# Start-up of the recurrent encoder: early token steps through their own buffer, later full token conversion, and wider packed digit pairs in the first round

A Trainium2 kernel in raw Bass, reviewed for correctness before it was run.

## The reference

~~~python
import numpy as np
import jax
import jax.numpy as jnp
def _softmax(x, axis=-1):
    return jax.nn.softmax(x, axis=axis)
def _gelu(x):
    return jax.nn.gelu(x, approximate=True)
def _silu(x):
    return jax.nn.silu(x)
def _sigmoid(x):
    return jax.nn.sigmoid(x)
def _layernorm(x, axis=-1, eps=1e-05):
    m = jnp.mean(x, axis=axis, keepdims=True)
    v = jnp.var(x, axis=axis, keepdims=True)
    return (x - m) / jnp.sqrt(v + eps)
def _scatter_add(tgt, idx, src, axis=0):
    return tgt.at[idx].add(src)
def _segment_sum(src, seg, n):
    return jax.ops.segment_sum(src, seg, n)
kernel_name = 'mk_rec_standalone_d1_rec_r8_b161b8'
def setup_inputs(seed: int=0):
    np.random.seed(seed)
    _w = jnp.asarray
    def _rec_inputs():
        import jax
        import jax.numpy as jnp
        _rk = jax.random.key(seed)
        r_goby_idx = jax.random.randint(jax.random.fold_in(_rk, 1), (2048,), 0, 100, jnp.int32)
        r_is_indel = jax.random.randint(jax.random.fold_in(_rk, 2), (2048,), 0, 2, jnp.int32)
        r_matches_ref = jax.random.randint(jax.random.fold_in(_rk, 3), (2048,), 0, 2, jnp.int32)
        r_from_seq = jax.random.randint(jax.random.fold_in(_rk, 4), (2048, 64), 0, 85, jnp.int32)
        r_to_seq = jax.random.randint(jax.random.fold_in(_rk, 5), (2048, 64), 0, 85, jnp.int32)
        r_count_fwd = jax.random.randint(jax.random.fold_in(_rk, 6), (2048,), 28, 99994, jnp.int32)
        r_count_rev = jax.random.randint(jax.random.fold_in(_rk, 7), (2048,), 22, 12498, jnp.int32)
        r_nwf_numbers = jax.random.randint(jax.random.fold_in(_rk, 8), (11, 2048, 32), 0, 100, jnp.int32)
        r_nwf_freqs = jax.random.randint(jax.random.fold_in(_rk, 9), (11, 2048, 32), 0, 1000, jnp.int32)
        return (r_goby_idx, r_is_indel, r_matches_ref, r_from_seq, r_to_seq, r_count_fwd, r_count_rev, r_nwf_numbers, r_nwf_freqs)
    r_goby_idx, r_is_indel, r_matches_ref, r_from_seq, r_to_seq, r_count_fwd, r_count_rev, r_nwf_numbers, r_nwf_freqs = _rec_inputs()
    def _L0_rec_setup():
        import jax, jax.numpy as jnp
        import numpy as np
        B = 512
        LS = 64
        LN = 32
        FM = [0, 0, 1, 1, 2, 2, 3, 3, 4, 5, 5]
        def lstm_last(x, Wx, Wh, b):
            Bs, H = (x.shape[0], Wh.shape[0])
            def step(carry, xt):
                h, c = carry
                g = xt @ Wx + h @ Wh + b
                i, f, gg, o = jnp.split(g, 4, axis=-1)
                c = jax.nn.sigmoid(f) * c + jax.nn.sigmoid(i) * jnp.tanh(gg)
                h = jax.nn.sigmoid(o) * jnp.tanh(c)
                return ((h, c), None)
            init = (jnp.zeros((Bs, H), x.dtype), jnp.zeros((Bs, H), x.dtype))
            (h, _), _ = jax.lax.scan(step, init, jnp.swapaxes(x, 0, 1))
            return h
        key = jax.random.key(seed)
        ks = jax.random.split(key, 24)
        s = 0.1
        inp = {}
        inp['goby_idx'] = jax.random.randint(ks[0], (B,), 0, 100)
        inp['is_indel'] = jax.random.randint(ks[1], (B,), 0, 2)
        inp['matches_ref'] = jax.random.randint(ks[2], (B,), 0, 2)
        inp['from_seq'] = jax.random.randint(ks[3], (B, LS), 0, 85)
        inp['to_seq'] = jax.random.randint(ks[4], (B, LS), 0, 85)
        inp['count_fwd'] = jax.random.randint(ks[5], (B,), 0, 12500)
        inp['count_rev'] = jax.random.randint(ks[6], (B,), 0, 12500)
        inp['nwf_numbers'] = jax.random.randint(ks[7], (11, B, LN), 0, 100)
        inp['nwf_freqs'] = jax.random.randint(ks[8], (11, B, LN), 0, 1000)
        inp['goby_emb'] = jax.random.normal(ks[9], (100, 4)) * s
        inp['bool_emb'] = jax.random.normal(ks[10], (2, 2)) * s
        inp['count_emb'] = jax.random.normal(ks[11], (12500, 5)) * s
        inp['base_emb'] = jax.random.normal(ks[12], (85, 6)) * s
        inp['seq_Wx'] = jax.random.normal(ks[13], (6, 256)) * s
        inp['seq_Wh'] = jax.random.normal(ks[14], (64, 256)) * s
        inp['seq_b'] = jnp.zeros((256,))
        inp['nwf_num_emb'] = jax.random.normal(ks[15], (6, 1000, 4)) * s
        inp['nwf_freq_emb'] = jax.random.normal(ks[16], (6, 1000, 4)) * s
        inp['nwf_Wx'] = jax.random.normal(ks[17], (6, 8, 32)) * s
        inp['nwf_Wh'] = jax.random.normal(ks[18], (6, 8, 32)) * s
        inp['nwf_b'] = jnp.zeros((6, 32))
        inp['reduce_W'] = jax.random.normal(ks[19], (234, 64)) * s
        inp['reduce_b'] = jnp.zeros((64,))
        return inp
    _L0_rec_all = _L0_rec_setup()
    _L0_rec_in = {k: v for k, v in _L0_rec_all.items() if k in ('goby_emb', 'bool_emb', 'count_emb', 'base_emb', 'seq_Wx', 'seq_Wh', 'seq_b', 'nwf_num_emb', 'nwf_freq_emb', 'nwf_Wx', 'nwf_Wh', 'nwf_b', 'reduce_W', 'reduce_b')}
    del _L0_rec_all
    return {'r_goby_idx': r_goby_idx, 'r_is_indel': r_is_indel, 'r_matches_ref': r_matches_ref, 'r_from_seq': r_from_seq, 'r_to_seq': r_to_seq, 'r_count_fwd': r_count_fwd, 'r_count_rev': r_count_rev, 'r_nwf_numbers': r_nwf_numbers, 'r_nwf_freqs': r_nwf_freqs, 'L0_rec_goby_emb': _L0_rec_in['goby_emb'], 'L0_rec_bool_emb': _L0_rec_in['bool_emb'], 'L0_rec_count_emb': _L0_rec_in['count_emb'], 'L0_rec_base_emb': _L0_rec_in['base_emb'], 'L0_rec_seq_Wx': _L0_rec_in['seq_Wx'], 'L0_rec_seq_Wh': _L0_rec_in['seq_Wh'], 'L0_rec_seq_b': _L0_rec_in['seq_b'], 'L0_rec_nwf_num_emb': _L0_rec_in['nwf_num_emb'], 'L0_rec_nwf_freq_emb': _L0_rec_in['nwf_freq_emb'], 'L0_rec_nwf_Wx': _L0_rec_in['nwf_Wx'], 'L0_rec_nwf_Wh': _L0_rec_in['nwf_Wh'], 'L0_rec_nwf_b': _L0_rec_in['nwf_b'], 'L0_rec_reduce_W': _L0_rec_in['reduce_W'], 'L0_rec_reduce_b': _L0_rec_in['reduce_b']}
def reference(r_goby_idx, r_is_indel, r_matches_ref, r_from_seq, r_to_seq, r_count_fwd, r_count_rev, r_nwf_numbers, r_nwf_freqs, L0_rec_goby_emb, L0_rec_bool_emb, L0_rec_count_emb, L0_rec_base_emb, L0_rec_seq_Wx, L0_rec_seq_Wh, L0_rec_seq_b, L0_rec_nwf_num_emb, L0_rec_nwf_freq_emb, L0_rec_nwf_Wx, L0_rec_nwf_Wh, L0_rec_nwf_b, L0_rec_reduce_W, L0_rec_reduce_b):
    import jax
    import jax.numpy as jnp
    def _L0_rec_ref(goby_emb, bool_emb, count_emb, base_emb, seq_Wx, seq_Wh, seq_b, nwf_num_emb, nwf_freq_emb, nwf_Wx, nwf_Wh, nwf_b, reduce_W, reduce_b, goby_idx, is_indel, matches_ref, from_seq, to_seq, count_fwd, count_rev, nwf_numbers, nwf_freqs):
        import jax, jax.numpy as jnp
        import numpy as np
        B = 512
        LS = 64
        LN = 32
        FM = [0, 0, 1, 1, 2, 2, 3, 3, 4, 5, 5]
        def lstm_last(x, Wx, Wh, b):
            Bs, H = (x.shape[0], Wh.shape[0])
            def step(carry, xt):
                h, c = carry
                g = xt @ Wx + h @ Wh + b
                i, f, gg, o = jnp.split(g, 4, axis=-1)
                c = jax.nn.sigmoid(f) * c + jax.nn.sigmoid(i) * jnp.tanh(gg)
                h = jax.nn.sigmoid(o) * jnp.tanh(c)
                return ((h, c), None)
            init = (jnp.zeros((Bs, H), x.dtype), jnp.zeros((Bs, H), x.dtype))
            (h, _), _ = jax.lax.scan(step, init, jnp.swapaxes(x, 0, 1))
            return h
        fm = jnp.array(FM)
        m_from = lstm_last(base_emb[from_seq], seq_Wx, seq_Wh, seq_b)
        m_to = lstm_last(base_emb[to_seq], seq_Wx, seq_Wh, seq_b)
        def enc(ne, fe, Wx, Wh, b, nums, fr):
            x = jnp.concatenate([ne[nums], fe[fr]], axis=-1)
            return lstm_last(x, Wx, Wh, b)
        nwf = jax.vmap(enc)(nwf_num_emb[fm], nwf_freq_emb[fm], nwf_Wx[fm], nwf_Wh[fm], nwf_b[fm], nwf_numbers, nwf_freqs)
        nwf = jnp.swapaxes(nwf, 0, 1).reshape(goby_idx.shape[0], 11 * 8)
        feats = jnp.concatenate([goby_emb[goby_idx], bool_emb[is_indel], bool_emb[matches_ref], m_from, m_to, count_emb[count_fwd], count_emb[count_rev], nwf], axis=-1)
        return jax.nn.relu(feats @ reduce_W + reduce_b)
    y = _L0_rec_ref(L0_rec_goby_emb, L0_rec_bool_emb, L0_rec_count_emb, L0_rec_base_emb, L0_rec_seq_Wx, L0_rec_seq_Wh, L0_rec_seq_b, L0_rec_nwf_num_emb, L0_rec_nwf_freq_emb, L0_rec_nwf_Wx, L0_rec_nwf_Wh, L0_rec_nwf_b, L0_rec_reduce_W, L0_rec_reduce_b, r_goby_idx, r_is_indel, r_matches_ref, r_from_seq, r_to_seq, r_count_fwd, r_count_rev, r_nwf_numbers, r_nwf_freqs)
    return y
_drawn_inputs = setup_inputs
def setup_inputs(seed=0):
    import zlib
    import numpy as np
    out = dict(_drawn_inputs(seed))
    spreads = {'L0_rec_seq_b': (0.0, 0.1), 'L0_rec_nwf_b': (0.0, 0.1), 'L0_rec_reduce_b': (0.0, 0.1)}
    factors = {}
    for name, (base, spread) in spreads.items():
        noise = np.random.default_rng([zlib.crc32(name.encode()), seed]).standard_normal(out[name].shape)
        drawn = base * np.exp(spread * noise) if base else spread * noise
        out[name] = jnp.asarray(drawn.astype(out[name].dtype))
    for name, factor in factors.items():
        out[name] = (out[name] * factor).astype(out[name].dtype)
    return out
~~~

## The kernel before

This version passed the check below.

Parts that the change does not touch are left out, as marked.

~~~python
from contextlib import ExitStack
from itertools import zip_longest
import numpy as np
import concourse.bass as bass
from concourse import mybir
F32 = mybir.dt.float32
BF16 = mybir.dt.bfloat16
I32 = mybir.dt.int32
I16 = mybir.dt.int16
U8 = mybir.dt.uint8
ALU = mybir.AluOpType
ACT = mybir.ActivationFunctionType
P = 128
B = 2048
SLOTS = B // P
LANES = P
SEQ_T, NWF_T = 64, 32
TOK_ROWS = 96
SEQ_H, SEQ_E, VOCAB = 64, 6, 85
NWF_H, NWF_E, NWF_ROWS = 8, 8, 1000
FEATURES = 11
COLS = FEATURES * LANES
SETS = [(0, 2), (2, 2), (4, 2), (6, 2), (8, 1), (9, 2)]
NSETS = len(SETS)
OUT = 64
CH = 512
CELLS = []
for _r in range(NWF_T):
    CELLS += [("seq", 2 * _r, 0), ("seq", 2 * _r, 1)]
    if _r:
        CELLS.append(("nwf", _r - 1, 1))
    CELLS += [("seq", 2 * _r + 1, 0), ("seq", 2 * _r + 1, 1), ("nwf", _r, 0)]
CELLS.append(("nwf", NWF_T - 1, 1))
NCELLS = len(CELLS)
NUMBER = {x: n for n, x in enumerate(CELLS)}
PARTS = [((0, 512, ((0, 0, 256), (1, 256, 256))), (512, 512, ((2, 0, 256), (3, 256, 256)))),
         ((1152, 256, ((5, 0, 256),)), (1024, 128, ((4, 0, 128),)))]
GATES = [(2, ACT.Tanh), (0, ACT.Sigmoid), (1, ACT.Sigmoid), (3, ACT.Sigmoid)]
FORGET = 2
PAIRS = []
for _m in (0, 4, 1, 2, 3, 5):
    if SETS[_m][1] == 2:
        PAIRS += [[(_ty, _m, (0, 1)), (_ty, _m, (2, 3))] for _ty in range(2)]
    else:
        PAIRS.append([(_ty, _m, (0, 1, 2, 3)) for _ty in range(2)])
NPAIRS = len(PAIRS)
ALL_PAIRS = NPAIRS * NWF_T
SET_LAST = [max(j for j, pair in enumerate(PAIRS) if pair[0][1] == m) for m in range(NSETS)]
SHARE = 2 * FEATURES * B // P
PAIRS_AT = [[] for _ in CELLS]
SETS_AT = [[] for _ in CELLS]
for _r in range(NWF_T):
    _j = NPAIRS * _r
    _share = [2, 2, 2, 3, 2] if _r == 0 else [2, 2, 1, 2, 2, 2]
    _first = NUMBER["seq", 2 * _r, 0]
    for _k, _n in enumerate(_share):
        PAIRS_AT[_first + _k] = list(range(_j, _j + _n))
        _j += _n
        SETS_AT[_first + _k + 1] += [(_r, m) for m in range(NSETS)
                                     if _j - _n <= NPAIRS * _r + SET_LAST[m] < _j]
FIRST_ROUNDS = 1
ROUND_AT = {(0, 3)[_r - 1] if _r < 3 else NUMBER["nwf", _r - 2, 0]: _r for _r in range(FIRST_ROUNDS, NWF_T)}
PACKED = (0, 1, 6)
ROUND_AWAY = 3.0 * 2 ** 30
AHEAD, X_RING = 2, 3
LOW_RING, HIGH_RING, HOT_RING, KEPT_RING = 4, 5, 2, 4
def later_seq(n):
    kind, step, k = CELLS[n]
    s = 2 * step + k + AHEAD
    return s if kind == "seq" and s < 2 * SEQ_T else None
LAST = NCELLS - 1
FIRST_NWF = NUMBER["nwf", 0, 0]
LAST_SEQ = NUMBER["seq", SEQ_T - 1, 1]
USES = [("sx", _s) for _s in range(AHEAD)]
for _n in range(NCELLS):
    _x = [("x", _r, _m) for _r, _m in SETS_AT[_n]]
    if CELLS[_n][0] == "seq":
        USES += [("gate", _n, 0), *_x, ("gate", _n, 1)]
        if later_seq(_n) is not None:
            USES.append(("sx", later_seq(_n)))
        USES.append(("gate", _n, 3))
    else:
        USES += [*_x, ("gate", _n, 0), ("gate", _n, 1), ("gate", _n, 3)]
    if _n == LAST_SEQ + 1:
        USES.append(("small",))
USES.append("dense")
USE = {x: n for n, x in enumerate(USES)}
LOW_BASE, LOW_BITS = 128.0, 0x4300
X_ROWS = 9 * SEQ_E
C_ID, C_RED, C_DIAG, C_LOW, C_HIGH, C_SEQ, C_XP, C_SLOT, C_QUARTER, C_LOWER, C_UPPER, C_ALL = 0, 128, 192, 256, 257, 258, 259, 262, 266, 270, 271, 272
def at_least(eng, sem, value):
    if value > 0:
        eng.wait_ge(sem, value)
def build(nc, few, tokens, indices, goby_emb, bool_emb, count_emb, tables, seq_x_w, seq_h_w, rows, bias, rest_rows,
          seq_rows, dense_rows, consts, out):
    ctx = ExitStack()
    with ctx:
        def sb(name, shape, dt, stack=ctx):
            return stack.enter_context(nc.sbuf_tensor(name, shape, dt))
        def sem(name):
            return ctx.enter_context(nc.semaphore(name))
        low_dram = nc.dram_tensor("low_digits", [NWF_T, NPAIRS, 4, 2, CH], BF16, kind="Internal").ap()
        high_dram = nc.dram_tensor("high_digits", [NWF_T, NPAIRS, 4, 2, CH], U8, kind="Internal").ap()
        byte_dram = nc.dram_tensor("low_bytes", [NWF_T, NPAIRS, 4 * CH * 2], U8, kind="Internal").ap()
        tok_dram = nc.dram_tensor("seq_tokens", [SEQ_T, SLOTS // 2, 2, 2, LANES], BF16, kind="Internal").ap()
        cst = sb("cst", [P, C_ALL], F32)
        seq_wh = sb("seq_wh", [P, 4, SEQ_H], F32)
        seq_wx = sb("seq_wx", [P, 4, SEQ_H], BF16)
        seq_out_w = sb("seq_out_w", [P, OUT], F32)
        nwf_w = sb("nwf_w", [P, 2, NSETS, 4, 64], F32)
        nwf_bias = sb("nwf_bias", [P, NSETS, 4], F32)
        tab = sb("tab", [P, 3, 2 * NSETS, 32], BF16)
        seq_tab = sb("seq_tab", [P, 64], BF16)
        rest_w = sb("rest_w", [P, OUT], F32)
        small_w = sb("small_w", [P, 4, OUT], F32)
        small_rows = sb("small_rows", [P, SLOTS, 32], F32)
        few_idx = sb("few_idx", [P, 5, SLOTS], I32)
        nwf_rows = sb("nwf_rows", [P, 2, NSETS * 4, 8], F32)
        def gather_small(pool, places):
            for n, s in places:
                table = (goby_emb, bool_emb, bool_emb, count_emb, count_emb)[n]
                at, width = ((0, 4), (4, 2), (6, 2), (8, 5), (13, 5))[n]
                nc.gpsimd.indirect_dma_start(
                    out=small_rows[:, s, at:at + width], out_offset=None, in_=table,
                    in_offset=bass.IndirectOffsetOnAxis(ap=few_idx[:, n, s:s + 1], axis=0)).then_inc(s_gather, 16)
        SMALL = [(n, s) for n in range(5) for s in range(SLOTS)]
        FIRST_GATHER = 12
# ... lines 128 to 133 left out
        seq_x = sb("seq_x", [P, X_RING, 2, CH], BF16)
        tok = sb("tok", [TOK_ROWS, 2, 4 * CH], BF16)
        seq_hot = sb("seq_hot", [TOK_ROWS, 2, 4 * CH], BF16)
        low = sb("low", [P, LOW_RING, 2, 4 * CH], BF16)
        high = sb("high", [P, HIGH_RING, 2, CH], U8)
        hot = sb("hot", [P, HOT_RING, 4, 2, CH], BF16)
        kept = sb("kept", [P, KEPT_RING, 2, CH], F32)
        gates = {g: sb(f"gate{g}", [P, 2, 2 * CH], F32) for g in (0, 1, 3)}
        ig = sb("ig", [P, 2 * CH], F32)
        tanh_c = sb("tanh_c", [P, 2 * CH], F32)
        raw = sb("raw", [P, 2, SHARE], I32)
        near = sb("near", [P, SHARE], I16)
        wrap = sb("wrap", [P, SHARE], I16)
        low_of = sb("low_of", [P, 2, SHARE], BF16)
        bytes_of = sb("bytes_of", [P, 2, SHARE], U8)
        high_of = sb("high_of", [P, 2, SHARE], U8)
        W = SEQ_T * 2 * B // P
        tok_raw = gates[0][:, :, :].rearrange("p a c -> p (a c)").bitcast(I32)
        tok_near = gates[1][:, 0, :].bitcast(I16)
        tok_wrap = gates[1][:, 1, :].bitcast(I16)
        tok_of = gates[3][:, 0, :].bitcast(BF16)
        spare = kept[:, :, :, :].rearrange("p a b c -> p (a b c)")
        NT, XB = 2 * NSETS + 1, 4 * SEQ_H
        room = [0]
        def part_of(words):
            room[0] += words
            return spare[:, room[0] - words:room[0]]
        def by_table(flat):
            return flat.rearrange("p (n d) -> p n d", n=NT)
        tab_f, tab_r = by_table(part_of(NT * 32)), by_table(part_of(NT * 32))
        tab_p = part_of(3 * NT * 16).bitcast(BF16).rearrange("p (j n d) -> p j n d", j=3, n=NT)
        xb_f, xb_r, xb_s, xb_t = (part_of(XB) for _ in range(4))
        xb_p = part_of(3 * XB // 2).bitcast(BF16).rearrange("p (j c) -> p j c", j=3)
        few_in = sb("few_in", [P, 5, SLOTS], I32)
        few_f = sb("few_f", [P, 5, SLOTS], F32)
        end = low[:, :, :, :].rearrange("p a b c -> p (a b c)").bitcast(F32)
        y_at = 4 * LANES
        rows_at = y_at + SLOTS * OUT
        dense_at = rows_at + FEATURES * OUT
        small = end[:, 0:y_at]
        y = end[:, y_at:rows_at].rearrange("b (s o) -> b s o", s=SLOTS)
        dense_row = end[:, rows_at:dense_at].rearrange("p (f o) -> p f o", f=FEATURES)
        dense_w = end[:, dense_at:dense_at + 4 * FEATURES * OUT].rearrange("p (f s o) -> p f s o", f=FEATURES, s=4)
        ab = [ctx.enter_context(nc.psum_tensor(f"ab{n}", [P, 2, CH], F32)) for n in range(2)]
        f_ps = ctx.enter_context(nc.psum_tensor("f_ps", [P, 2, CH], F32))
        e_ps = ctx.enter_context(nc.psum_tensor("e_ps", [P, 2, CH], F32))
        s_few = sem("s_few")
        s_tokens = sem("s_tokens")
        s_cst = sem("s_cst")
        s_tables = sem("s_tables")
        s_x_w = sem("s_x_w")
        s_h_w = sem("s_h_w")
        s_rows = sem("s_rows")
        s_bias = sem("s_bias")
        s_late = sem("s_late")
        s_chain = sem("s_chain")
        s_few_idx = sem("s_few_idx")
        s_small_set = sem("s_small_set")
        tokens_made = sem("tokens_made")
        tokens_stored = sem("tokens_stored")
        raw_here = [sem(f"raw_here{n}") for n in range(2)]
        digits_made = sem("digits_made")
        digits_stored = [sem(f"digits_stored{n}") for n in range(2)]
        s_gather = sem("s_gather")
        tok_here = [sem(f"tok_here{n}") for n in range(2)]
        seq_hot_ready = sem("seq_hot_ready")
        ab_ready = sem("ab_ready")
        ab_done = sem("ab_done")
# ... lines 202 to 225 left out
        def flat(bank):
            return bank[:, :, :].rearrange("p b c -> p (b c)")
        def in_sbuf(n):
            return slice(0, sum(widths(n)))
        def in_psum(n):
            wp, wq = widths(n)
            return slice(CH - wp, CH + wq)
        def h_of(n):
            kind, _, k = CELLS[n]
            return seq_h[:, k, :, :].rearrange("p b c -> p (b c)") if kind == "seq" else nwf_h[k][:, :]
        def c_of(n):
            kind, _, k = CELLS[n]
            return seq_c[:, k, :] if kind == "seq" else nwf_c[k][:, :]
        def begin_use(pe, what):
            at_least(pe, ab_done, USE[what] - 1)
            return ab[USE[what] % 2]
        def ab_is_done(eng, what):
            at_least(eng, ab_done, USE[what] + 1)
        chain = [0]
        def link(dve, ins):
            chain[0] += 1
            ins.then_inc(s_chain, 1)
            dve.wait_ge(s_chain, chain[0])
        def in_range(dve, near, wrap, src, rows, to=None):
            link(dve, nc.vector.tensor_scalar(near, src, float(-rows), float(rows - 1), ALU.max, ALU.min))
            link(dve, nc.vector.tensor_scalar(wrap, near, 0.0, float(rows), ALU.is_lt, ALU.mult))
            return nc.vector.tensor_tensor(near if to is None else to, near, wrap, ALU.add)
        def make_few(dve):
            dve.wait_ge(s_few, 16)
            for a, b, rows in ((0, 1, 100), (1, 3, 2), (3, 5, 12500)):
                link(dve, in_range(dve, few_f[:, a:b, :], few_idx[:, a:b, :], few_in[:, a:b, :], rows))
            nc.vector.tensor_copy(few_idx[:, :, :], few_f[:, :, :]).then_inc(s_few_idx, 1)
        def make_tokens(dve):
            dve.wait_ge(s_tokens, 16)
            in_range(dve, tok_near, tok_wrap, tok_raw, VOCAB, tok_of).then_inc(tokens_made, 1)
        def load_raw(sp, r):
            at_least(sp, digits_made, r - 1)
            sp.dma_start(raw[:, r % 2, :], indices[:, r, :]).then_inc(raw_here[r % 2], 16)
        def make_digits(dve, r):
            dve.wait_ge(raw_here[r % 2], 16 * (r // 2 + 1))
            link(dve, in_range(dve, near[:, :], wrap[:, :], raw[:, r % 2, :], NWF_ROWS))
            at_least(dve, digits_stored[r % 2], 48 * (r // 2))
            nc.vector.tensor_scalar(low_of[:, r % 2, :].bitcast(I16), near[:, :], 127, LOW_BITS,
                                    ALU.bitwise_and, ALU.bitwise_or)
            link(dve, nc.vector.tensor_scalar(wrap[:, :], near[:, :], 7, 7, ALU.logical_shift_right, ALU.bitwise_and))
            nc.vector.tensor_scalar(bytes_of[:, r % 2, :], low_of[:, r % 2, :], -LOW_BASE, None, ALU.add)
            nc.vector.tensor_copy(high_of[:, r % 2, :], wrap[:, :]).then_inc(digits_made, 1)
        def store_digits(sp, r):
            sp.wait_ge(digits_made, r + 1)
            for to, of in ((low_dram[r, :, :, :, :].rearrange("j g u c -> (j g u c)"), low_of),
                           (byte_dram[r, :, :].rearrange("j c -> (j c)"), bytes_of),
                           (high_dram[r, :, :, :, :].rearrange("j g u c -> (j g u c)"), high_of)):
                sp.dma_start(to.rearrange("(p c) -> p c", p=P), of[:, r % 2, :]).then_inc(digits_stored[r % 2], 16)
        def in_parts(dve, parts, left, rest):
            for part in range(3):
# ... lines 281 to 297 left out
            nc.vector.tensor_copy(tab[:, :, :, :], tab_p[:, :, 0:2 * NSETS, :])
            for j in range(3):
                nc.vector.tensor_copy(seq_tab[:, 3 * SEQ_E * j:3 * SEQ_E * (j + 1)].rearrange("p (i d) -> p i d", i=3),
                                      tab_p[:, :, 2 * NSETS, 0:SEQ_E])
            nc.vector.memset(seq_tab[:, X_ROWS:X_ROWS + 3], 1.0)
        def load_tokens(sp, s):
            step, k = divmod(s, 2)
            at_least(sp, seq_hot_ready, s - 1)
            if s == 0:
                sp.wait_ge(tokens_stored, 16)
            sp.dma_start(tok[:, s % 2, :],
                         tok_dram[step:step + 1, 4 * k:4 * k + 4, :, :, :].rearrange("t h z o l -> t (h z o l)")
                         .to_broadcast([TOK_ROWS, 4 * CH])).then_inc(tok_here[s % 2], 16)
        def seq_compare(dve, s):
            at_least(dve, tok_here[s % 2], 16 * (s // 2 + 1))
            if s >= 2:
                at_least(dve, ab_ready, USE["sx", s - 2] + 1)
            nc.vector.tensor_scalar(seq_hot[:, s % 2, :], tok[:, s % 2, :], cst[0:TOK_ROWS, C_SEQ:C_SEQ + 1], None,
                                    ALU.is_equal).then_inc(seq_hot_ready, 1)
        def seq_lookup(pe, s):
            at_least(pe, seq_hot_ready, s + 1)
            to = begin_use(pe, ("sx", s))
            view = seq_hot[:, s % 2, :].rearrange("p (q h z l) -> p q h z l", q=2, h=2, z=2)
            for q in range(2):
                for z in range(2):
                    for c in range(2):
                        last = nc.tensor.matmul(to[64 * z + 32 * c:64 * z + 32 * c + 32, q, :],
                                                seq_tab[0:TOK_ROWS, 32 * c:32 * c + 32], view[:, q, :, z, :],
                                                start=True, stop=True)
            last.then_inc(ab_ready, 1)
        def seq_store_x(act, s):
            act.wait_ge(ab_ready, USE["sx", s] + 1)
            nc.scalar.copy(seq_x[:, s % X_RING, :, :], ab[USE["sx", s] % 2][:, :, :]).then_inc(ab_done, 1)
        def words_of(p):
            return low[:, p % LOW_RING, 0, :]
        def load_pair(sp, p):
            step, j = divmod(p, NPAIRS)
            if j == 0:
                sp.wait_ge(digits_stored[step % 2], 48 * (step // 2 + 1))
            at_least(sp, hot_ready, p - LOW_RING + 1)
            if j in PACKED:
                sp.dma_start(words_of(p).bitcast(U8), byte_dram[step:step + 1, j, :].to_broadcast([P, 8 * CH])
                             ).then_inc(low_here[p % LOW_RING], 16)
            else:
                sp.dma_start(low[:, p % LOW_RING, :, :],
                             low_dram[step:step + 1, j, :, :, :].rearrange("t (h g) u c -> t h (g u c)", h=2)
                             .to_broadcast([P, 2, 4 * CH])).then_inc(low_here[p % LOW_RING], 16)
            at_least(sp, kept_ready, p - HIGH_RING + 1)
            for g in range(4):
                sp.dma_start(high[32 * g:32 * g + 32, p % HIGH_RING, :, :].rearrange("p u c -> p (u c)"),
                             high_dram[step, j, g:g + 1, :, :].rearrange("g u c -> g (u c)")
                             .to_broadcast([32, 2 * CH])).then_inc(high_here[p % HIGH_RING], 16)
        def compare_pair(dve, p):
            at_least(dve, low_here[p % LOW_RING], 16 * (p // LOW_RING + 1))
            at_least(dve, looked_up, p - HOT_RING + 1)
            if p % NPAIRS in PACKED:
                words = words_of(p)
                nc.vector.tensor_scalar(hot[:, p % HOT_RING, :, 1, :],
                                        words.bitcast(I16).rearrange("p (g c) -> p g c", g=4), ROUND_AWAY,
                                        cst[:, C_UPPER:C_UPPER + 1], ALU.add, ALU.is_equal)
                nc.vector.tensor_scalar(hot[:, p % HOT_RING, :, 0, :],
                                        words.bitcast(U8).rearrange("p (g c u) -> p g c u", g=4, u=2)[:, :, :, 0],
                                        cst[:, C_LOWER:C_LOWER + 1], None, ALU.is_equal).then_inc(hot_ready, 1)
                return
            nc.vector.tensor_scalar(hot[:, p % HOT_RING, :, :, :].rearrange("p g u c -> p (g u c)"),
                                    low[:, p % LOW_RING, :, :].rearrange("p u c -> p (u c)"),
                                    cst[:, C_LOW:C_LOW + 1], None, ALU.is_equal).then_inc(hot_ready, 1)
        def look_up(pe, p):
            at_least(pe, hot_ready, p + 1)
            at_least(pe, kept_ready, p)
            for i, (ty, m, _) in enumerate(PAIRS[p % NPAIRS]):
                for part in range(3):
                    for g in range(4):
                        last = nc.tensor.matmul(e_ps[32 * g:32 * g + 32, i, :], tab[:, part, 2 * m + ty, :],
                                                hot[:, p % HOT_RING, g, i, :],
                                                start=(part == 0), stop=(part == 2))
            last.then_inc(looked_up, 1)
        def keep_wanted(dve, p):
            at_least(dve, high_here[p % HIGH_RING], 4 * 16 * (p // HIGH_RING + 1))
            at_least(dve, looked_up, p + 1)
            if p >= KEPT_RING:
                r, j = divmod(p - KEPT_RING, NPAIRS)
                dve.wait_ge(ab_ready, USE["x", r, PAIRS[j][0][1]] + 1)
            wanted = high[:, p % HIGH_RING, :, :].rearrange("p u c -> p (u c)")
            wanted = wanted.rearrange("p (c u) -> p u c" if p % NPAIRS in PACKED else "p (u c) -> p u c", u=2)
            nc.vector.scalar_tensor_tensor(out=kept[:, p % KEPT_RING, :, :], in0=wanted,
                                           scalar=cst[:, C_HIGH:C_HIGH + 1], in1=e_ps[:, :, :],
                                           op0=ALU.is_equal, op1=ALU.mult).then_inc(kept_ready, 1)
        def set_input(pe, r, m):
            first, last_pair = SET_LAST[m] - (SETS[m][1] == 2), SET_LAST[m]
            at_least(pe, kept_ready, NPAIRS * r + last_pair + 1)
            to = begin_use(pe, ("x", r, m))
            n = SETS[m][1] * LANES
            units = [(ty, k, q, p, i) for p in range(first, last_pair + 1)
                     for i, (ty, _, quads) in enumerate(PAIRS[p]) for k, q in enumerate(quads)]
            for ty, k, q, p, i in units:
                last = nc.tensor.matmul(to[32 * q:32 * q + 32, 0, 0:n], cst[:, C_RED + 32 * ty:C_RED + 32 * ty + 32],
                                        kept[:, (NPAIRS * r + p) % KEPT_RING, i, k * n:(k + 1) * n],
                                        start=(ty == 0), stop=(ty == 1))
            last.then_inc(ab_ready, 1)
# ... lines 398 to 409 left out
        def gate(pe, n, g):
            kind, step, k = CELLS[n]
            place = GATES[g][0]
            h = h_of(n)
            wp = widths(n)[0]
            if g == 0:
# ... lines 416 to 419 left out
                if step:
                    at_least(pe, h_ready, NUMBER[kind, step - 1, k] + 1)
                    if kind == "nwf":
                        pe.wait_ge(q_moved[k], 32 * step)
            if g == FORGET:
                at_least(pe, c_ready, n)
# ... lines 426 to 428 left out
            def tiles(lhs, rhs, spans, start, stop):
# ... lines 430 to 439 left out
                return last
            def h_rhs(rows, block, a, b):
                if kind == "nwf" and block:
                    return nwf_hq[k][rows, a:b]
# ... lines 444 to 451 left out
            else:
                x = nwf_x[:, step % 2, :]
                for sets in zip_longest(*(block[2] for block in PARTS[k])):
# ... lines 455 to 458 left out
                    if step:
                        last = tiles(lambda rows, half, block: nwf_w[rows, half, sets[block][0], place, :],
                                     h_rhs, spans, False, True)
            last.then_inc(f_ready if g == FORGET else ab_ready, 1)
        def pieces(n, g):
            kind, _, k = CELLS[n]
# ... lines 465 to 467 left out
            return [(block, wp * block + a, c, nwf_bias[:, m, GATES[g][0]:GATES[g][0] + 1])
                    for block in range(2) for m, a, c in PARTS[k][block][2]]
        def at_h(to, of, parts, function):
            for block, a, c, bias in parts:
                for half in range(2):
# ... lines 473 to 477 left out
            return last
        def in_place(to, of, n, g):
            if CELLS[n][0] == "seq":
                return nc.scalar.activation(to, of, GATES[g][1])
# ... lines 482 to 524 left out
        def new_h(pool, n):
# ... lines 526 to 529 left out
            if kind == "nwf" and step:
                pool.wait_ge(q_moved[k], 32 * step)
            nc.gpsimd.tensor_tensor(h_of(n), gates[3][:, n % 2, cols], tanh_c[:, cols],
                                    ALU.mult).then_inc(h_ready, 1)
# ... lines 534 to 548 left out
        def place_dense_w(dve):
            dve.wait_ge(dense_here, 16)
            nc.vector.tensor_tensor(dense_w, dense_row[:, :, None, :].to_broadcast([P, FEATURES, 4, OUT]),
                                    cst[:, None, C_SLOT:C_SLOT + 4, None].to_broadcast([P, FEATURES, 4, OUT]),
                                    ALU.mult).then_inc(dense_ready, 1)
        def place_small_w(dve):
            dve.wait_ge(s_late, 32)
            nc.vector.tensor_tensor(small_w[:, :, :], rest_w[:, None, :].to_broadcast([P, 4, OUT]),
                                    cst[:, C_QUARTER:C_QUARTER + 4, None].to_broadcast([P, 4, OUT]),
                                    ALU.mult).then_inc(small_w_ready, 1)
        def sums_of(quad):
            bank = e_ps if quad < 2 else ab[USE["dense"] % 2]
            return bank[:, quad % 2, 0:4 * OUT]
        def dense_nwf(pe, k):
            pe.wait_ge(h_ready, NUMBER["nwf", NWF_T - 1, k] + 1)
            (pat, wp, _), (qat, wq, _) = PARTS[k]
            for block, at, w, a in ((0, pat, wp, 0), (1, qat, wq, wp)):
                pe.wait_ge(dense_step, 2 * k + block + 1)
                for j in range(w // LANES):
                    for r in range(4):
                        rows = slice(32 * r, 32 * r + 32)
                        last = nc.tensor.matmul(sums_of(r ^ (2 * block)), nwf_h[k][rows, a + j * LANES:a + (j + 1) * LANES],
                                                dense_w[rows, at // LANES + j, :, :].rearrange("p s o -> p (s o)"),
                                                start=False, stop=(k == 1 and block == 1 and j == w // LANES - 1),
                                                skip_group_check=True)
                last.then_inc(dense_step, 1)
        with nc.Block() as block:
            @block.sync
            def _(sp):
                load_raw(sp, 0)
                sp.dma_start(tok_raw, tokens).then_inc(s_tokens, 16)
                load_raw(sp, 1)
                store_digits(sp, 0)
                load_pair(sp, 0)
                sp.wait_ge(tokens_made, 1)
                sp.dma_start(tok_dram.rearrange("t (k h) z o l -> (t k) (h z o l)", k=2), tok_of
                             ).then_inc(tokens_stored, 16)
                for s in range(AHEAD):
                    load_tokens(sp, s)
                for p in range(1, LOW_RING):
                    load_pair(sp, p)
                sp.dma_start(few_in[:, :, :], few).then_inc(s_few, 16)
                load_raw(sp, 2)
                for s in range(2, 2 + AHEAD):
                    load_tokens(sp, s)
                for dst, src in ((rest_w[:, :], rest_rows), (seq_out_w[:, :], seq_rows)):
                    sp.dma_start(dst, src).then_inc(s_late, 16)
                for n in range(NCELLS):
                    for p in PAIRS_AT[n]:
                        load_later(sp, p + LOW_RING)
                    if n == LAST_SEQ + 1:
                        sp.wait_ge(hot_ready, ALL_PAIRS)
                        sp.dma_start(end[:, rows_at:dense_at], dense_rows).then_inc(dense_here, 16)
                    s = later_seq(n)
                    if s is not None and s + 2 < 2 * SEQ_T:
                        load_tokens(sp, s + 2)
                    if n >= 2 and CELLS[n - 2][0] == "nwf" and CELLS[n - 2][1] + 1 < NWF_T:
                        move_q(sp, n - 2)
                    if n - 1 in ROUND_AT:
                        store_digits(sp, ROUND_AT[n - 1])
                        if ROUND_AT[n - 1] + 2 < NWF_T:
                            load_raw(sp, ROUND_AT[n - 1] + 2)
                for z in range(2):
                    sp.wait_ge(y_ready, z + 1)
                    sp.dma_start(out.rearrange("(b s) o -> b s o", s=SLOTS)[:, 8 * z:8 * z + 8, :],
                                 y[:, 8 * z:8 * z + 8, :]).then_inc(y_stored, 16)
                sp.wait_ge(y_stored, 32)
            @block.vector
            def _(dve):
                nc.vector.memset(seq_tab[:, :], 0.0)
                make_digits(dve, 0)
                make_tokens(dve)
                make_x_weights(dve)
                make_tables(dve)
                for s in range(AHEAD):
                    seq_compare(dve, s)
                for p in range(HOT_RING):
                    compare_pair(dve, p)
                for n in range(NCELLS):
                    if n:
                        add_c(dve, n - 1)
                    pairs = PAIRS_AT[n]
                    compared = [p + HOT_RING for p in pairs if p + HOT_RING < ALL_PAIRS]
                    for p in pairs[:1]:
                        keep_wanted(dve, p)
                    if later_seq(n) is not None:
                        seq_compare(dve, later_seq(n))
                    if n in ROUND_AT and CELLS[n][0] == "seq":
                        make_digits(dve, ROUND_AT[n])
                    if n == 10:
                        make_few(dve)
                    elif n == 12:
                        place_small_w(dve)
                    for p in compared[:2]:
                        compare_pair(dve, p)
                        if p == compared[0] and n in ROUND_AT and CELLS[n][0] == "nwf":
                            make_digits(dve, ROUND_AT[n])
                    for p in pairs[1:]:
                        keep_wanted(dve, p)
                    for p in compared[2:]:
                        compare_pair(dve, p)
                    if n == LAST:
                        place_dense_w(dve)
                    scale_c(dve, n)
                add_c(dve, LAST)
                dve.wait_ge(dense_step, 5)
                for z in range(2):
                    nc.vector.tensor_scalar(y[:, 8 * z:8 * z + 8, :].rearrange("b (q s) o -> b q (s o)", q=2),
                                            (e_ps, ab[USE["dense"] % 2])[z][:, :, 0:4 * OUT],
                                            0.0, None, ALU.max).then_inc(y_ready, 1)
            @block.gpsimd
            def _(pool):
# ... lines 661 to 668 left out
                for n in range(NCELLS):
                    if 0 < n <= FIRST_NWF or n == LAST:
                        new_h(pool, n - 1)
                    if later_seq(n) is not None:
# ... lines 673 to 770 left out
def constants():
# ... lines 772 to 781 left out
    c[:, C_HIGH] = high
    c[:, C_SEQ] = np.where(p < VOCAB, p, -1)
    c[:, C_QUARTER:C_QUARTER + 4] = p[:, None] // 32 == np.arange(4)[None, :]
    c[:, C_SLOT:C_SLOT + 4] = (p[:, None] % 32) // 8 == np.arange(4)[None, :]
    row = p % 64
    for j in range(3):
        c[:, C_XP + j] = (row // (3 * SEQ_E) == j) * (row < X_ROWS) + (row == X_ROWS + j)
    return c
def laid_out(f):
    few = np.stack([f[k] for k in ("r_goby_idx", "r_is_indel", "r_matches_ref", "r_count_fwd", "r_count_rev")])
    seqs = np.stack([f["r_from_seq"], f["r_to_seq"]]).reshape(2, LANES, 2, 4, 2, SEQ_T)
    tokens = seqs.transpose(5, 2, 3, 0, 4, 1).reshape(P, SEQ_T * 2 * B // P)
    kinds = [f[k].reshape(FEATURES, LANES, 4, 4, NWF_T) for k in ("r_nwf_numbers", "r_nwf_freqs")]
    stream = np.empty((NWF_T, NPAIRS, 4, 2, CH), np.int32)
    for j, pair in enumerate(PAIRS):
        for u, (ty, m, quads) in enumerate(pair):
            first, count = SETS[m]
            unit = kinds[ty][first:first + count, :, quads[0]:quads[-1] + 1]
            to = stream[:, j].reshape(NWF_T, 4, CH, 2)[..., u] if j in PACKED else stream[:, j, :, u, :]
            to[...] = unit.transpose(4, 3, 2, 0, 1).reshape(NWF_T, 4, CH)
    indices = stream.reshape(NWF_T, P, SHARE).transpose(1, 0, 2)
    tables = np.zeros((P, 2 * NSETS + 1, 32), np.float32)
    for ty, k in enumerate(("L0_rec_nwf_num_emb", "L0_rec_nwf_freq_emb")):
        for m in range(NSETS):
            for a in range(8):
                part = f[k][m, a * P:min((a + 1) * P, NWF_ROWS), :]
                tables[:part.shape[0], 2 * m + ty, 4 * a:4 * a + 4] = part
    tables[:VOCAB, 2 * NSETS, :SEQ_E] = f["L0_rec_base_emb"]
    seq_x_w = np.zeros((2, 64, 4 * SEQ_H), np.float32)
    seq_x_w[:, :X_ROWS, :] = np.tile(f["L0_rec_seq_Wx"], (9, 1))
    seq_x_w[:, X_ROWS:X_ROWS + 3, :] = f["L0_rec_seq_b"]
    seq_h_w = np.tile(f["L0_rec_seq_Wh"], (2, 1)).reshape(P, 4, SEQ_H)
    by_row = [np.tile(f[k].transpose(1, 0, 2).reshape(NWF_H, NSETS * 4, 8), (8, 1, 1))
              for k in ("L0_rec_nwf_Wh", "L0_rec_nwf_Wx")]
    rows = np.stack([np.concatenate(by_row), np.concatenate(by_row[::-1])], axis=1)
    bias = np.tile(f["L0_rec_nwf_b"].reshape(NSETS, 4, NWF_H).transpose(2, 0, 1), (SLOTS, 1, 1))
    w, b = f["L0_rec_reduce_W"], f["L0_rec_reduce_b"]
    rest_rows = np.zeros((4, 32, OUT), np.float32)
    rest_rows[:, :19] = np.concatenate([w[0:8], w[136:146], b[None, :]])
    dense_rows = np.tile(w[146:234].reshape(FEATURES, NWF_H, OUT).transpose(1, 0, 2), (SLOTS, 1, 1))
    return [few.reshape(5, P, SLOTS).transpose(1, 0, 2), tokens, indices, f["L0_rec_goby_emb"], f["L0_rec_bool_emb"],
            f["L0_rec_count_emb"], tables, seq_x_w.reshape(P, 4 * SEQ_H), seq_h_w, rows, bias, rest_rows.reshape(P, OUT), w[8:136],
            dense_rows.reshape(P, FEATURES * OUT),            constants()]
_NAMES = ["few", "tokens", "indices", "goby_emb", "bool_emb", "count_emb", "tables", "seq_x_w", "seq_h_w", "rows",
          "bias", "rest_rows", "seq_rows", "dense_rows", "consts"]
def kernel(**inputs):
    import concourse.bacc as bacc
    from concourse.bass_utils import run_bass_kernel_spmd
    nc = bacc.Bacc("TRN2", target_bir_lowering=False, num_devices=1)
    arrays, args = {}, []
    for name, a in zip(_NAMES, laid_out({k: np.asarray(v) for k, v in inputs.items()})):
        a = np.ascontiguousarray(a)
        arrays[f"in_{name}"] = a
        args.append(nc.dram_tensor(f"in_{name}", a.shape, mybir.dt.from_np(a.dtype), kind="ExternalInput").ap())
    args.append(nc.dram_tensor("out_y", (B, OUT), F32, kind="ExternalOutput").ap())
    build(nc, *args)
    r = run_bass_kernel_spmd(nc, [arrays], core_ids=[0])
    return r.results[0]["out_y"]
~~~

## The change

The start of the kernel is reordered so that the first LSTM steps wait for less data. The first four rows of sequence tokens go through a small load, conversion and DRAM bounce of their own, and the full token conversion moves into cell 0. The first seven digit pairs use the packed byte form, which halves a pair's low-digit broadcast bytes, and digit rounds 1 and 2 are made slightly later. Token scratch gets its own SBUF, because the gate buffers are now in use when the full conversion runs.

~~~diff
--- before.py
+++ after.py
@@ -58,12 +58,16 @@
         _j += _n
         SETS_AT[_first + _k + 1] += [(_r, m) for m in range(NSETS)
                                      if _j - _n <= NPAIRS * _r + SET_LAST[m] < _j]
 FIRST_ROUNDS = 1
-ROUND_AT = {(0, 3)[_r - 1] if _r < 3 else NUMBER["nwf", _r - 2, 0]: _r for _r in range(FIRST_ROUNDS, NWF_T)}
+ROUND_AT = {NUMBER["nwf", _r - 2, 0] if _r > 1 else 1: _r for _r in range(FIRST_ROUNDS, NWF_T)}
 PACKED = (0, 1, 6)
+FIRST_PACKED = 7
 ROUND_AWAY = 3.0 * 2 ** 30
 AHEAD, X_RING = 2, 3
+FIRST_TOKENS = 4
+def is_packed(p):
+    return p < FIRST_PACKED or p % NPAIRS in PACKED
 LOW_RING, HIGH_RING, HOT_RING, KEPT_RING = 4, 5, 2, 4
 def later_seq(n):
     kind, step, k = CELLS[n]
     s = 2 * step + k + AHEAD
@@ -90,9 +94,9 @@
 C_ID, C_RED, C_DIAG, C_LOW, C_HIGH, C_SEQ, C_XP, C_SLOT, C_QUARTER, C_LOWER, C_UPPER, C_ALL = 0, 128, 192, 256, 257, 258, 259, 262, 266, 270, 271, 272
 def at_least(eng, sem, value):
     if value > 0:
         eng.wait_ge(sem, value)
-def build(nc, few, tokens, indices, goby_emb, bool_emb, count_emb, tables, seq_x_w, seq_h_w, rows, bias, rest_rows,
+def build(nc, few, first_tokens, tokens, indices, goby_emb, bool_emb, count_emb, tables, seq_x_w, seq_h_w, rows, bias, rest_rows,
           seq_rows, dense_rows, consts, out):
     ctx = ExitStack()
     with ctx:
         def sb(name, shape, dt, stack=ctx):
@@ -101,8 +105,9 @@
             return ctx.enter_context(nc.semaphore(name))
         low_dram = nc.dram_tensor("low_digits", [NWF_T, NPAIRS, 4, 2, CH], BF16, kind="Internal").ap()
         high_dram = nc.dram_tensor("high_digits", [NWF_T, NPAIRS, 4, 2, CH], U8, kind="Internal").ap()
         byte_dram = nc.dram_tensor("low_bytes", [NWF_T, NPAIRS, 4 * CH * 2], U8, kind="Internal").ap()
+        first_dram = nc.dram_tensor("first_digits", [FIRST_TOKENS, 4 * CH], BF16, kind="Internal").ap()
         tok_dram = nc.dram_tensor("seq_tokens", [SEQ_T, SLOTS // 2, 2, 2, LANES], BF16, kind="Internal").ap()
         cst = sb("cst", [P, C_ALL], F32)
         seq_wh = sb("seq_wh", [P, 4, SEQ_H], F32)
         seq_wx = sb("seq_wx", [P, 4, SEQ_H], BF16)
@@ -147,12 +152,12 @@
         low_of = sb("low_of", [P, 2, SHARE], BF16)
         bytes_of = sb("bytes_of", [P, 2, SHARE], U8)
         high_of = sb("high_of", [P, 2, SHARE], U8)
         W = SEQ_T * 2 * B // P
-        tok_raw = gates[0][:, :, :].rearrange("p a c -> p (a c)").bitcast(I32)
-        tok_near = gates[1][:, 0, :].bitcast(I16)
-        tok_wrap = gates[1][:, 1, :].bitcast(I16)
-        tok_of = gates[3][:, 0, :].bitcast(BF16)
+        tok_raw = sb("tok_raw", [P, W], I32)
+        tok_near = sb("tok_near", [P, W], I16)
+        first_raw = sb("first_raw", [P, FIRST_TOKENS * W // P], I32)
+        first_near = sb("first_near", [P, FIRST_TOKENS * W // P], I16)
         spare = kept[:, :, :, :].rearrange("p a b c -> p (a b c)")
         NT, XB = 2 * NSETS + 1, 4 * SEQ_H
         room = [0]
         def part_of(words):
@@ -178,8 +183,9 @@
         f_ps = ctx.enter_context(nc.psum_tensor("f_ps", [P, 2, CH], F32))
         e_ps = ctx.enter_context(nc.psum_tensor("e_ps", [P, 2, CH], F32))
         s_few = sem("s_few")
         s_tokens = sem("s_tokens")
+        s_first = sem("s_first")
         s_cst = sem("s_cst")
         s_tables = sem("s_tables")
         s_x_w = sem("s_x_w")
         s_h_w = sem("s_h_w")
@@ -188,8 +194,10 @@
         s_late = sem("s_late")
         s_chain = sem("s_chain")
         s_few_idx = sem("s_few_idx")
         s_small_set = sem("s_small_set")
+        first_made = sem("first_made")
+        first_stored = sem("first_stored")
         tokens_made = sem("tokens_made")
         tokens_stored = sem("tokens_stored")
         raw_here = [sem(f"raw_here{n}") for n in range(2)]
         digits_made = sem("digits_made")
@@ -254,11 +262,17 @@
             dve.wait_ge(s_few, 16)
             for a, b, rows in ((0, 1, 100), (1, 3, 2), (3, 5, 12500)):
                 link(dve, in_range(dve, few_f[:, a:b, :], few_idx[:, a:b, :], few_in[:, a:b, :], rows))
             nc.vector.tensor_copy(few_idx[:, :, :], few_f[:, :, :]).then_inc(s_few_idx, 1)
+        def tokens_of(dve, raw, near):
+            return in_range(dve, near[:, :], raw[:, :].bitcast(I16)[:, 0:near.shape[1]], raw[:, :], VOCAB,
+                            near[:, :].bitcast(BF16))
+        def make_first_tokens(dve):
+            dve.wait_ge(s_first, 16)
+            tokens_of(dve, first_raw, first_near).then_inc(first_made, 1)
         def make_tokens(dve):
             dve.wait_ge(s_tokens, 16)
-            in_range(dve, tok_near, tok_wrap, tok_raw, VOCAB, tok_of).then_inc(tokens_made, 1)
+            tokens_of(dve, tok_raw, tok_near).then_inc(tokens_made, 1)
         def load_raw(sp, r):
             at_least(sp, digits_made, r - 1)
             sp.dma_start(raw[:, r % 2, :], indices[:, r, :]).then_inc(raw_here[r % 2], 16)
         def make_digits(dve, r):
@@ -303,12 +317,16 @@
         def load_tokens(sp, s):
             step, k = divmod(s, 2)
             at_least(sp, seq_hot_ready, s - 1)
             if s == 0:
+                sp.wait_ge(first_stored, 16)
+            elif s == FIRST_TOKENS:
                 sp.wait_ge(tokens_stored, 16)
-            sp.dma_start(tok[:, s % 2, :],
-                         tok_dram[step:step + 1, 4 * k:4 * k + 4, :, :, :].rearrange("t h z o l -> t (h z o l)")
-                         .to_broadcast([TOK_ROWS, 4 * CH])).then_inc(tok_here[s % 2], 16)
+            if s < FIRST_TOKENS:
+                of = first_dram[s:s + 1, :]
+            else:
+                of = tok_dram[step:step + 1, 4 * k:4 * k + 4, :, :, :].rearrange("t h z o l -> t (h z o l)")
+            sp.dma_start(tok[:, s % 2, :], of.to_broadcast([TOK_ROWS, 4 * CH])).then_inc(tok_here[s % 2], 16)
         def seq_compare(dve, s):
             at_least(dve, tok_here[s % 2], 16 * (s // 2 + 1))
             if s >= 2:
                 at_least(dve, ab_ready, USE["sx", s - 2] + 1)
@@ -334,9 +352,9 @@
             step, j = divmod(p, NPAIRS)
             if j == 0:
                 sp.wait_ge(digits_stored[step % 2], 48 * (step // 2 + 1))
             at_least(sp, hot_ready, p - LOW_RING + 1)
-            if j in PACKED:
+            if is_packed(p):
                 sp.dma_start(words_of(p).bitcast(U8), byte_dram[step:step + 1, j, :].to_broadcast([P, 8 * CH])
                              ).then_inc(low_here[p % LOW_RING], 16)
             else:
                 sp.dma_start(low[:, p % LOW_RING, :, :],
@@ -349,9 +367,9 @@
                              .to_broadcast([32, 2 * CH])).then_inc(high_here[p % HIGH_RING], 16)
         def compare_pair(dve, p):
             at_least(dve, low_here[p % LOW_RING], 16 * (p // LOW_RING + 1))
             at_least(dve, looked_up, p - HOT_RING + 1)
-            if p % NPAIRS in PACKED:
+            if is_packed(p):
                 words = words_of(p)
                 nc.vector.tensor_scalar(hot[:, p % HOT_RING, :, 1, :],
                                         words.bitcast(I16).rearrange("p (g c) -> p g c", g=4), ROUND_AWAY,
                                         cst[:, C_UPPER:C_UPPER + 1], ALU.add, ALU.is_equal)
@@ -378,9 +396,9 @@
             if p >= KEPT_RING:
                 r, j = divmod(p - KEPT_RING, NPAIRS)
                 dve.wait_ge(ab_ready, USE["x", r, PAIRS[j][0][1]] + 1)
             wanted = high[:, p % HIGH_RING, :, :].rearrange("p u c -> p (u c)")
-            wanted = wanted.rearrange("p (c u) -> p u c" if p % NPAIRS in PACKED else "p (u c) -> p u c", u=2)
+            wanted = wanted.rearrange("p (c u) -> p u c" if is_packed(p) else "p (u c) -> p u c", u=2)
             nc.vector.scalar_tensor_tensor(out=kept[:, p % KEPT_RING, :, :], in0=wanted,
                                            scalar=cst[:, C_HIGH:C_HIGH + 1], in1=e_ps[:, :, :],
                                            op0=ALU.is_equal, op1=ALU.mult).then_inc(kept_ready, 1)
         def set_input(pe, r, m):
@@ -575,28 +593,33 @@
         with nc.Block() as block:
             @block.sync
             def _(sp):
                 load_raw(sp, 0)
-                sp.dma_start(tok_raw, tokens).then_inc(s_tokens, 16)
-                load_raw(sp, 1)
+                sp.dma_start(first_raw[:, :], first_tokens).then_inc(s_first, 16)
                 store_digits(sp, 0)
+                sp.wait_ge(first_made, 1)
+                sp.dma_start(first_dram.rearrange("s c -> (s c)").rearrange("(p c) -> p c", p=P),
+                             first_near[:, :].bitcast(BF16)).then_inc(first_stored, 16)
                 load_pair(sp, 0)
-                sp.wait_ge(tokens_made, 1)
-                sp.dma_start(tok_dram.rearrange("t (k h) z o l -> (t k) (h z o l)", k=2), tok_of
-                             ).then_inc(tokens_stored, 16)
                 for s in range(AHEAD):
                     load_tokens(sp, s)
                 for p in range(1, LOW_RING):
                     load_pair(sp, p)
-                sp.dma_start(few_in[:, :, :], few).then_inc(s_few, 16)
-                load_raw(sp, 2)
-                for s in range(2, 2 + AHEAD):
+                sp.dma_start(tok_raw[:, :], tokens).then_inc(s_tokens, 16)
+                load_raw(sp, 1)
+                for s in range(2, FIRST_TOKENS):
                     load_tokens(sp, s)
                 for dst, src in ((rest_w[:, :], rest_rows), (seq_out_w[:, :], seq_rows)):
                     sp.dma_start(dst, src).then_inc(s_late, 16)
                 for n in range(NCELLS):
                     for p in PAIRS_AT[n]:
                         load_later(sp, p + LOW_RING)
+                    if n == 0:
+                        sp.wait_ge(tokens_made, 1)
+                        sp.dma_start(tok_dram.rearrange("t (k h) z o l -> (t k) (h z o l)", k=2),
+                                     tok_near[:, :].bitcast(BF16)).then_inc(tokens_stored, 16)
+                        sp.dma_start(few_in[:, :, :], few).then_inc(s_few, 16)
+                        load_raw(sp, 2)
                     if n == LAST_SEQ + 1:
                         sp.wait_ge(hot_ready, ALL_PAIRS)
                         sp.dma_start(end[:, rows_at:dense_at], dense_rows).then_inc(dense_here, 16)
                     s = later_seq(n)
@@ -616,9 +639,9 @@
             @block.vector
             def _(dve):
                 nc.vector.memset(seq_tab[:, :], 0.0)
                 make_digits(dve, 0)
-                make_tokens(dve)
+                make_first_tokens(dve)
                 make_x_weights(dve)
                 make_tables(dve)
                 for s in range(AHEAD):
                     seq_compare(dve, s)
@@ -632,10 +655,8 @@
                     for p in pairs[:1]:
                         keep_wanted(dve, p)
                     if later_seq(n) is not None:
                         seq_compare(dve, later_seq(n))
-                    if n in ROUND_AT and CELLS[n][0] == "seq":
-                        make_digits(dve, ROUND_AT[n])
                     if n == 10:
                         make_few(dve)
                     elif n == 12:
                         place_small_w(dve)
@@ -646,8 +667,12 @@
                     for p in pairs[1:]:
                         keep_wanted(dve, p)
                     for p in compared[2:]:
                         compare_pair(dve, p)
+                    if n == 0:
+                        make_tokens(dve)
+                    if n in ROUND_AT and CELLS[n][0] == "seq":
+                        make_digits(dve, ROUND_AT[n])
                     if n == LAST:
                         place_dense_w(dve)
                     scale_c(dve, n)
                 add_c(dve, LAST)
@@ -796,10 +821,12 @@
     for j, pair in enumerate(PAIRS):
         for u, (ty, m, quads) in enumerate(pair):
             first, count = SETS[m]
             unit = kinds[ty][first:first + count, :, quads[0]:quads[-1] + 1]
-            to = stream[:, j].reshape(NWF_T, 4, CH, 2)[..., u] if j in PACKED else stream[:, j, :, u, :]
-            to[...] = unit.transpose(4, 3, 2, 0, 1).reshape(NWF_T, 4, CH)
+            rounds = unit.transpose(4, 3, 2, 0, 1).reshape(NWF_T, 4, CH)
+            for r in range(NWF_T):
+                to = stream[r, j].reshape(4, CH, 2)[..., u] if is_packed(NPAIRS * r + j) else stream[r, j, :, u, :]
+                to[...] = rounds[r]
     indices = stream.reshape(NWF_T, P, SHARE).transpose(1, 0, 2)
     tables = np.zeros((P, 2 * NSETS + 1, 32), np.float32)
     for ty, k in enumerate(("L0_rec_nwf_num_emb", "L0_rec_nwf_freq_emb")):
         for m in range(NSETS):
@@ -818,12 +845,13 @@
     w, b = f["L0_rec_reduce_W"], f["L0_rec_reduce_b"]
     rest_rows = np.zeros((4, 32, OUT), np.float32)
     rest_rows[:, :19] = np.concatenate([w[0:8], w[136:146], b[None, :]])
     dense_rows = np.tile(w[146:234].reshape(FEATURES, NWF_H, OUT).transpose(1, 0, 2), (SLOTS, 1, 1))
-    return [few.reshape(5, P, SLOTS).transpose(1, 0, 2), tokens, indices, f["L0_rec_goby_emb"], f["L0_rec_bool_emb"],
+    first_tokens = tokens[:FIRST_TOKENS].reshape(P, -1)
+    return [few.reshape(5, P, SLOTS).transpose(1, 0, 2), first_tokens, tokens, indices, f["L0_rec_goby_emb"], f["L0_rec_bool_emb"],
             f["L0_rec_count_emb"], tables, seq_x_w.reshape(P, 4 * SEQ_H), seq_h_w, rows, bias, rest_rows.reshape(P, OUT), w[8:136],
             dense_rows.reshape(P, FEATURES * OUT),            constants()]
-_NAMES = ["few", "tokens", "indices", "goby_emb", "bool_emb", "count_emb", "tables", "seq_x_w", "seq_h_w", "rows",
+_NAMES = ["few", "first_tokens", "tokens", "indices", "goby_emb", "bool_emb", "count_emb", "tables", "seq_x_w", "seq_h_w", "rows",
           "bias", "rest_rows", "seq_rows", "dense_rows", "consts"]
 def kernel(**inputs):
     import concourse.bacc as bacc
     from concourse.bass_utils import run_bass_kernel_spmd
~~~

## The check

The check is the build for the chip, then a run in the instruction-level simulator with its race detector on. The run must end, and the outputs must be finite and agree with the reference within bounds. The ways it can end:

A. it passes
B. a data race: two accesses to the same memory (SBUF, PSUM or DRAM) that nothing orders, a PSUM bank conflict among them
C. a semaphore race: a wait that different increments can meet, or an increment or clear that is not ordered with a wait and can change what the wait sees
D. deadlock or hang: instructions wait on each other for ever, whether the build finds the cycle, the simulator stops, or the run times out
E. NaN or inf turns up in an output or on the way
F. wrong values: finite, but they differ from the reference by more than the check allows
G. a read of memory that was never written or still holds another tile's data, or an access out of bounds
H. the build refuses the kernel: no space, an operand or instruction that the hardware rules do not allow, or a check of the builder such as low-precision accumulation
I. the chip stops the program with an error

## The review, before the run

**SBUF space (least trusted).** The token scratch used to lie inside `gates`.
- New bytes per partition: `tok_raw` 8192, `tok_near` 4096, `first_raw` 256, `first_near` 128, so 12672 in all.
- The visible allocations of the old version sum to about 156.5 KB. The six hidden lines must hold `seq_h`, `seq_c`, `nwf_h`, `nwf_c`, `nwf_hq` and `nwf_x`, about 41.5 KB by their uses. That makes about 198.0 KB before and 210.7 KB after.
- The Trainium skill's SBUF page gives 224 KiB less 16 KiB of descriptor scratch, so about 208 KiB. About 2.3 KB remain. If each `nwf_hq` is a full 512 columns wide, about 0.8 KB remains. It is tight, but it fits.

**Conversion in place.** `tokens_of` puts `wrap` in the int16 view of `raw` and writes the bf16 result over `near`.
- The clamp reads all of `raw` and is linked before `wrap` overwrites it. The wrap step is linked before the add.
- The add reads and writes 2-byte elements at equal addresses. `make_digits` already adds in place.
- The values 0..84 are exact in bf16. The store waits on `first_made` or `tokens_made`, carried by the add itself.

**Layout of the first tokens.** `tokens` is [128, 2048] and row s is (t, k) with s = 2t + k. `tokens[:4].reshape(P, -1)` gives 64 elements per partition. `first_dram` flattened as `(p c)` also has c = 64, so row s comes back intact. `load_tokens` reads it for s < 4. `_NAMES`, the returned list and the parameters of `build` all place `first_tokens` second.

**DRAM ordering.** SP waits for `first_stored` at s == 0 and for `tokens_stored` at s == 4. SP issues s = 0..3 before the loop. It issues s = 4 in trip 0, after the `n == 0` store of `tok_dram`. Every later read follows in SP order.

**Deadlock at start.**
- SP waits for `digits_made` 1, then `first_made`. DVE makes both in that order, from loads already issued.
- In trip 0, `load_pair(5)` needs `hot_ready` 2 and `kept_ready` 1. DVE supplies these through its preamble compares and `keep_wanted(0)`.
- SP then waits for `tokens_made`. Before `make_tokens`, DVE needs pairs 0–3 and token rows up to 2, all loaded in SP's preamble.
- `load_tokens(4)` needs `seq_hot_ready` 3, which comes from `seq_compare(2)` in DVE trip 0.

**Digit rounds.** `ROUND_AT` is now {1: 1, 4: 2, 10: 3, ...}.
- Round 1 is made in DVE trip 1 and stored in SP trip 2. Pair 11 is loaded in SP trip 3, after pair index 7, where `digits_stored[1]` must reach 48.
- Round 2 is made in trip 4, where `compared` is [11, 12], so the nwf branch is reached. It is stored in SP trip 5 and first loaded in trip 9 as pair 22.
- `load_raw(2)` is in SP trip 0, well ahead of the wait for `raw_here[0]` at 32. Slot reuse is held by `at_least(sp, digits_made, r - 1)`.

**Packed pairs.** Host and device use the same `is_packed(11 * r + j)`.
- `stream[r, j]` is contiguous, so its reshape is a writable view.
- `byte_dram` is written for every pair. `compare_pair` and `keep_wanted` treat u as the unit index whatever the type, so pair 2, with mixed types, is safe.
- The step of 256 at 3·2^30 rounds a low byte up to 127 downward.
- A packed pair fills only half a `low` slot, and only that half is read. The next unpacked pair writes both halves.

**Buffers and counts.** `tok`, `low`, `high`, `hot` and `kept` keep their ring waits. Each new semaphore has one producer and one increment event, and `s_chain` counts in DVE order. `few_in` is loaded in SP trip 0 and used in DVE trip 10. PSUM use is unchanged. Freeing `gates` from token scratch removes an alias.

A 0.87, B 0.03, C 0.01, D 0.03, E 0.01, F 0.01, G 0.01, H 0.03, I 0.00

Forecast: A.

## The result

The version passed the check. It also gave the right result on a Trainium2 chip.

## Which parts matter

Each of these was run through the same check:

- the change without its part at lines 590 to 620 (from `sp.dma_start(few_in[:, :, :], few).then_inc(s_few, 16)`) of the kernel before: deadlocked ("DeadlockException: Deadlock detected! / simulate(): machine quiescent with 42 timeline(s) still parked — deadlock: /   core 0 I-13733: parked on DeviceAcquire { device: Engine { engine: PE, component: WAIT_STAGE }, role: OTHER, parts: DeviceParts { mask: 65535, mode: 0 } }")

## Why

**Early token path.** Each handoff carries a wait.
- DVE's last add in `tokens_of` increments `first_made`. SP waits on it before storing `first_near` to `first_dram`.
- `load_tokens` waits on `first_stored` at s == 0, so rows 0 to 3 are read after the store has landed. It waits on `tokens_stored` at `s == FIRST_TOKENS`, and later rows follow in SP order.
- `tokens[:FIRST_TOKENS].reshape(P, -1)` gives 64 values per partition. The `(p c)` store uses the same 64, so row s returns intact.

**Two orders inside SP's trip 0.**
- The `n == 0` block, which stores `tok_dram`, stands before the `load_tokens(sp, s + 2)` that issues s = 4. With the order swapped, SP would wait on `tokens_stored` ahead of its own store and never reach it (not run).
- Before that block SP issues pairs 4 and 5. Pair 5 needs `hot_ready` 2 and `kept_ready` 1. DVE supplies these with its preamble compares and `keep_wanted` of pair 0.
- At `sp.wait_ge(tokens_made, 1)`, what DVE still needs of SP's loads is at most pairs 0 to 3, token rows up to 2 and `tokens`. SP's preamble has issued all of them.

**Digit round 1.** `ROUND_AT` key 1 puts `make_digits` in DVE trip 1 and `store_digits` in SP trip 2. Pair 11, the first of round 1, is loaded in SP trip 3, where pair loads come before the store of that trip. Key 1 is therefore the latest that works. With key 2, SP would wait on `digits_stored[1]` in trip 3 ahead of its own store (not run).

**Token scratch.** The full conversion now runs in DVE trip 0, when cell 0 uses the gate buffers. The old scratch views lay in `gates[0]`, `gates[1]` and `gates[3]`. Left there, they would have shared bytes with live gate values (not run). `tok_raw` and `tok_near` are now separate tensors. Writing `wrap` over `raw` is safe because `link` waits for the clamp, the last reader of the int32 tokens in `raw`.

**Packed pairs.** Host layout, broadcast load, compare and mask all ask `is_packed` with the same p. Near 3·2^30 the fp32 spacing is 256, so a low byte of at most 127 rounds away. If only some of these places had changed, pairs 2 to 5 of round 0 would be read in another layout than the one they were laid out or loaded in (not run).

**The run with a part left out.** It deadlocked. By line count, the part at lines 590 to 620 covers three pieces: the preamble loads of `tok_raw` and `load_raw(sp, 1)` in place of those of `few_in` and `load_raw(sp, 2)`, the `n == 0` block, and the replacement of `make_tokens(dve)` by `make_first_tokens(dve)`.
- Without it, SP stands at `sp.wait_ge(first_made, 1)`, before `load_pair(sp, 0)`. No call to `make_first_tokens` is left anywhere.
- DVE stands at `dve.wait_ge(s_tokens, 16)`, after `make_digits(dve, 0)` and before `make_x_weights(dve)`. The old load of `tokens` is gone from SP's start and the new one was in the part left out.
- Each waits for an increment that nobody issues, rather than for the other. The printed message names a parked PE, which fits an engine starved further down. It does not name the two semaphores.

**Not settled.** That run shows that the halves of the move depend on each other. It does not test the position of each statement, the scratch move or the packing alone. The free SBUF is not printed; the pass shows only that the tensors fit.

## On a chip

The result states that this version also gave the right result on a Trainium2 chip, so for correctness little is left open beyond timings and inputs that run did not meet. By the VectorE page of the Trainium skill, a dependent read on the same engine still needs a semaphore; the new conversion has one through `link`. No time is shown, so whether the new start-up is faster stays open.

## The review in hindsight

The forecast was right. What decided it was the DRAM-ordering and deadlock sections together with the digit-round section. They matched `digits_made` and `first_made` with their sources, placed the `tok_dram` store before the issue of s = 4 in trip 0, and counted round 1 as made in DVE trip 1, stored in SP trip 2 and first needed in SP trip 3. These are among the waits that the reordering could have turned into a standstill. The run with a part left out did stop in a deadlock, by the code at the waits on `first_made` and `s_tokens`.

The review named SBUF space as least trusted, from an estimate that had to guess the left-out allocations. The pass shows that everything fits but does not confirm the margin. The review also did not say that round 1 has no slack: one cell later and SP would block on itself. That is a matter of emphasis, and no step in the review is shown wrong.

## What to carry to other kernels

When a load and a conversion are moved out of a kernel's preamble, list each semaphore with the statement that raises it and the one that waits. Then check that the raise is still issued, and on a shared queue that it comes before the wait. The run with part of the move left out deadlocked because a wait and its source no longer stood in the program together. When scratch borrowed another buffer's bytes, check whether the moved work now runs while that buffer is live.
